# A change to a kernel

A Trainium2 kernel in raw Bass. Each change is traced through the code before it is run; then its result is given, and at the end why.

## The inputs

From the reference program:

~~~python
kernel_name = 'mk_xattn_ffn_d2_seqx_r8_77e9d5'
~~~

The reference program's inputs, by name, type and shape:

~~~text
x: float32 [4, 256, 256]
itok_BxS_13_99985: int32 [4, 256]
ctx_2048: float32 [4, 256, 256]
L0_ffn_weight: bfloat16 [256, 256]
L1_xattn_Wq: float32 [256, 256]
L1_xattn_bq: float32 [256]
L1_xattn_Wkv: float32 [256, 512]
L1_xattn_bkv: float32 [512]
L1_xattn_Wp: float32 [256, 256]
L1_xattn_bp: float32 [256]
L1_ffn_weight: float32 [256, 256]
L1_ffn_bias: float32 [256]
~~~

## The kernel

This version passes the check below. Parts that the changes do not touch are left out, as marked.

~~~python
from contextlib import ExitStack
import concourse.bass as bass
from concourse import mybir
P = 128
F32 = mybir.dt.float32
BF16 = mybir.dt.bfloat16
I16 = mybir.dt.int16
I32 = mybir.dt.int32
ALU = mybir.AluOpType
ACT = mybir.ActivationFunctionType
AX = mybir.AxisListType
EPS = 1e-5
ROUND = 1.5 * 2.0 ** 23
# ... lines 14 to 18 left out
PARTS = 3
def build(nc, x, tok, ctx_in, w8, wq, bq, wkv, bkv, wp, bp, wt, bt, out):
    T = x.shape[0] * x.shape[1]
    D = x.shape[2]
    NT = T // P
    NK = ctx_in.shape[0] * ctx_in.shape[1]
    KT = NK // P
    E = ctx_in.shape[0]
    C = D // P
    H = 16
    HD = D // H
    NP = H // 2
    PER = VOCAB // E
    SCALE = 1.0 / HD ** 0.5
    assert (T, D, NK, E) == (1024, 256, 1024, 4)
    x_v = x.rearrange("b s d -> (b s) d").rearrange("(p t) d -> p t d", t=NT)
    out_v = out.rearrange("b s d -> (b s) d").rearrange("(p t) d -> p t d", t=NT)
    tok_v = tok.rearrange("b s -> (b s)").rearrange("(p t) -> p t", t=NT)
    ctx_v = ctx_in.rearrange("e r d -> (e r) d").rearrange("(r p) d -> p r d", p=P)
    with ExitStack() as st:
        def sb(name, shape, dt=F32):
            return st.enter_context(nc.sbuf_tensor(name, shape, dt))
        def sem(name):
            return st.enter_context(nc.semaphore(name))
        xs = sb("xs", [P, NT, D])
        hs = sb("hs", [P, NT, D])
# ... lines 45 to 50 left out
        wq_s = sb("wq_s", [P, C, D])
        wp_s = sb("wp_s", [P, C, D])
# ... lines 53 to 55 left out
        bq_b = sb("bq_b", [P, D])
        bp_b = sb("bp_b", [P, D])
        bt_b = sb("bt_b", [P, D])
        identf = sb("identf", [P, P])
        identb = sb("identb", [P, P], BF16)
        onesf = sb("onesf", [P, P])
        half = sb("half", [P, NT])
        kv = sb("kv", [P, KT, 2 * D])
        kmax = sb("kmax", [P, KT, H])
        kscale = sb("kscale", [P, KT, H])
        kinv = sb("kinv", [P, KT, H])
# ... lines 67 to 73 stand in the diff
        vdiag = sb("vdiag", [P, C, P])
        vscale = sb("vscale", [P, D])
        vinv = sb("vinv", [P, D])
        vq = sb("vq", [P, KT, D])
# ... lines 78 to 91 left out
        wtT = sb("wtT", [P, C, D])
        stats = sb("stats", [P, NT, 6])
        mv = sb("mv", [P, NT, 2])
        vareps = sb("vareps", [P, NT])
        rstd = sb("rstd", [P, NT])
        nmr = sb("nmr", [P, NT])
        hT = sb("hT", [P, 2, C, P])
# ... lines 99 to 110 left out
        G = 2
        NG = NT // G
        ft = sb("ft", [P, 2, G * D])
        fe = sb("fe", [P, 2, G * D])
# ... lines 115 to 154 stand in the diff
        TRB = [4, 5]
        KVB = [6, 7]
# ... lines 157 to 164 stand in the diff
        idents = sem("idents")
        consts = sem("consts")
        dve_done, act_done, pool_done = sem("dve_done"), sem("act_done"), sem("pool_done")
        ctxT_full, ctxT_d, ctxT_a = sem("ctxT_full"), sem("ctxT_d"), sem("ctxT_a")
        kv_full, kv_ready = sem("kv_full"), sem("kv_ready")
        wide_full, wide_used = sem("wide_full"), sem("wide_used")
        stats_ready, rstd_ready, h_ready = sem("stats_ready"), sem("rstd_ready"), sem("h_ready")
        hT_full, hT_ready = sem("hT_full"), sem("hT_ready")
        z_full, z_sel = sem("z_full"), sem("z_sel")
        sig_ready, gu_ready, guT_full, guT_ready = sem("sig_ready"), sem("gu_ready"), sem("guT_full"), sem("guT_ready")
        y_full, x1_ready = sem("y_full"), sem("x1_ready")
        st2, rstd2, h2_ready = sem("st2"), sem("rstd2"), sem("h2_ready")
        kinv_ready, kn_ready, kround, kd_ready = sem("kinv_ready"), sem("kn_ready"), sem("kround"), sem("kd_ready")
        khi, krest1, kmid, krest2, klo = sem("khi"), sem("krest1"), sem("kmid"), sem("krest2"), sem("klo")
        vmax_ready, vdiag_ready, vinv_ready = sem("vmax_ready"), sem("vdiag_ready"), sem("vinv_ready")
        vn_ready, vals_ready = sem("vn_ready"), sem("vals_ready")
        w_ready = sem("w_ready")
        keysT_full, keysT_ready = sem("keysT_full"), sem("keysT_ready")
        hmax_ready, hinv_ready = sem("hmax_ready"), sem("hinv_ready")
        ft_ready, h8_ready, h8T_full, h8T_ready = sem("ft_ready"), sem("h8_ready"), sem("h8T_full"), sem("h8T_ready")
# ... lines 185 to 197 stand in the diff
        DM = sum(dve_moves(u) for u in range(H))
        AM = H - DM
        def moved(eng, t, u):
            if dve_moves(u):
# ... lines 202 to 223 stand in the diff
            for g in range(2):
                sp.dma_start(ctx[:, 4 * g:4 * g + 4, :], ctx_v[:, 4 * g:4 * g + 4, :]).then_inc(ld_ctx[g], 16)
            sp.dma_start(wkv_s[:, :, :], wkv.rearrange("(c p) n -> p c n", p=P)).then_inc(ld_wkv, 16)
            sp.dma_start(w8_s[:, :, :], w8.rearrange("(c p) n -> p c n", p=P)).then_inc(ld_w8, 16)
            sp.dma_start(wt_s[:, :, :], wt.rearrange("(c p) n -> p c n", p=P)).then_inc(ld_wt, 16)
            sp.dma_start(wq_s[:, :, :], wq.rearrange("(c p) n -> p c n", p=P)).then_inc(ld_wq, 16)
            sp.dma_start(wp_s[:, :, :], wp.rearrange("(c p) n -> p c n", p=P)).then_inc(ld_wp, 16)
            for b_s, b in ((bq_b, bq), (bp_b, bp), (bt_b, bt)):
# ... lines 232 to 238 stand in the diff
            n = [0]
            def step(ins):
                n[0] += 1
                ins.then_inc(pool_done, 1)
                pool.wait_ge(pool_done, n[0])
            g = nc.gpsimd
            g.memset(identf[:, :], 0.0).then_inc(consts, 1)
            g.memset(identb[:, :], 0.0).then_inc(consts, 1)
            g.memset(onesf[:, :], 1.0).then_inc(consts, 1)
            g.memset(half[:, :], -0.5).then_inc(consts, 1)
            pool.wait_ge(consts, 4)
            for m in (identf, identb):
# ... lines 251 to 257 stand in the diff
                step(g.tensor_tensor(nm, mean, rs, ALU.mult))
                g.tensor_scalar(nm, nm, -1.0, None, ALU.mult).then_inc(signal, 1)
            pool.wait_ge(stats_ready, 1)
            inverse_root(mv[:, :, 0], mv[:, :, 1], vareps[:, :], rstd[:, :], nmr[:, :], half[:, :], rstd_ready)
            def keys_and_values(s):
                kk = kv[:, :, 0:D].rearrange("p r (h d) -> p r h d", d=HD)
                def wide(a):
                    return a[:, :, :].unsqueeze(3).broadcast_to([P, KT, H, HD])
                if s == 0:
                    pool.wait_ge(kinv_ready, 1)
                    g.tensor_tensor(kq[:, :, :, :], kk, wide(kinv), ALU.mult).then_inc(kn_ready, 1)
                if s == 1:
                    pool.wait_ge(kround, 1)
                    g.tensor_tensor(krest[:, :, :, :], kq[:, :, :, :], wide(kscale), ALU.mult).then_inc(kd_ready, 1)
                k3 = krest[:, :, :, :].rearrange("p r h d -> p (r h) d")
                if s == 2:
                    pool.wait_ge(khi, 1)
                    g.tensor_tensor(k3, k3, ksplit[:, :, 0, :], ALU.subtract).then_inc(krest1, 1)
                if s == 3:
                    pool.wait_ge(kmid, 1)
                    g.tensor_tensor(k3, k3, ksplit[:, :, 1, :], ALU.subtract).then_inc(krest2, 1)
                if s == 4:
                    pool.wait_ge(vinv_ready, 1)
                    g.tensor_tensor(vq[:, :, :], kv[:, :, D:2 * D],
                                    vinv[:, :].unsqueeze(1).broadcast_to([P, KT, D]), ALU.mult).then_inc(vn_ready, 1)
            for s in range(NT):
                if s < 5:
                    keys_and_values(s)
# ... lines 286 to 339 stand in the diff
            act.dma_start(xs[:, :, :], x_v).then_inc(ld_x, 16)
            act.dma_start(tokens[:, :], tok_v).then_inc(ld_tok, 16)
            act.dma_start(bkv_b[:, :], bkv.partition_broadcast(P)).then_inc(ld_bkv, 16)
            for g in range(2):
                act.wait_ge(ctxT_full, 2 * g + 2)
                a.copy(ctxT[:, 1, 512 * g:512 * g + 512], ps[:, 2 * g + 1, :]).then_inc(ctxT_a, 1)
            act.wait_ge(rstd_ready, 1)
            for t in range(NT):
                a.activation(hs[:, t, :], xs[:, t, :], ACT.Identity, bias=nmr[:, t:t + 1],
                             scale=rstd[:, t:t + 1]).then_inc(h_ready, 1)
            def copy_hT(t):
# ... lines 351 to 353 left out
                a.copy(hT[:, t % 2, :, :], ps[:, TRB[0], 0:D].rearrange("p (c q) -> p c q", c=C)).then_inc(hT_ready, 1)
            def copy_guT(t):
# ... lines 356 to 358 left out
                a.copy(guT[:, t % 2, :, :], ps[:, TRB[1], 0:D].rearrange("p (c q) -> p c q", c=C)).then_inc(guT_ready, 1)
            def second_norm(t):
                act.wait_ge(rstd2, t + 1)
                a.activation(hs[:, t, :], xs[:, t, :], ACT.Identity, bias=nmr[:, t:t + 1],
                             scale=rstd[:, t:t + 1]).then_inc(h2_ready, 1)
            def key_parts(s):
                k3 = krest[:, :, :, :].rearrange("p r h d -> p (r h) d")
                for i, (need, done) in enumerate(((kd_ready, khi), (krest1, kmid), (krest2, klo))):
                    if s == 3 + i:
                        act.wait_ge(need, 1)
                        a.copy(ksplit[:, :, i, :], k3).then_inc(done, 1)
            copy_hT(0)
            for s in range(NT + 1):
# ... lines 372 to 379 left out
                    a.activation(sig[:, s % 2, :], zsel[:, s % 2, :], ACT.Sigmoid).then_inc(sig_ready, 1)
                if s >= 2:
# ... lines 382 to 390 stand in the diff
                    act.wait_ge(h8_ready, g - 1)
                a.activation(ft[:, g % 2, :], hs[:, G * g:G * g + G, :].rearrange("p t d -> p (t d)"), ACT.Copy,
                             scale=hinv[:, 0:1]).then_inc(ft_ready, 1)
            scale_ft(0)
            for g in range(NG):
                if g + 1 < NG:
                    scale_ft(g + 1)
                act.wait_ge(h8T_full, g + 1)
                a.copy(h8T[:, g % 2, :, :].rearrange("p c q -> p (c q)"),
                       ps[:, 6 + g % 2, :].bitcast(BF16)[:, 0:G * D]).then_inc(h8T_ready, 1)
                act.wait_ge(o8_full, g + 1)
# ... lines 402 to 430 stand in the diff
                    act.wait_ge(t_full, i + 1)
                    if i >= 2:
# ... lines 433 to 440 stand in the diff
                    if u >= 1:
# ... lines 442 to 458 stand in the diff
            n = [0]
            def step(ins):
                n[0] += 1
                ins.then_inc(dve_done, 1)
                dve.wait_ge(dve_done, n[0])
            dve.wait_ge(ld_x, 16)
            for t in range(NT):
                last = v.bn_stats(stats[:, t, :], xs[:, t, :])
# ... lines 467 to 484 left out
            for r in range(KT):
                dve.wait_ge(kv_full, r + 1)
                v.tensor_tensor(kv[:, r, :], ps[:, KVB[r % 2], :], bkv_b[:, :], ALU.add).then_inc(kv_ready, 1)
# ... lines 488 to 504 left out
            def background(s):
                if s == 0:
                    v.tensor_reduce(vmax[:, :], kv[:, :, D:2 * D].rearrange("p r c -> p c r"), AX.X, ALU.max,
                                    apply_absolute_value=True).then_inc(vmax_ready, 1)
                    dve.wait_ge(ld_w8, 16)
                    v.tensor_reduce(wamax[:, :], w8_s[:, :, :], AX.XY, ALU.max,
                                    apply_absolute_value=True).then_inc(w_ready, 1)
# ... lines 512 to 522 left out
                if s == 2:
                    wide_wait()
                    wide_free(v.tensor_copy(vscale[:, :], ps[:, 7, 0:D]))
                    v.reciprocal(vinv[:, :], vscale[:, :]).then_inc(vinv_ready, 1)
                if s == 3:
                    wide_wait()
                    wide_free(v.tensor_reduce(w1[:, 0:1], ps[0:1, 7, 0:P], AX.X, ALU.max))
                    v.tensor_scalar(w1[:, 1:2], w1[:, 0:1], 1.0 / E4M3_MAX, 1e-12, ALU.mult, ALU.max).then_inc(w_ready, 1)
# ... lines 531 to 536 left out
                if s == 5:
# ... lines 538 to 541 left out
                    v.tensor_scalar(vals[:, :, :], vq[:, :, :], ROUND, ROUND, ALU.add, ALU.subtract).then_inc(vals_ready, 1)
                if s == 6:
                    dve.wait_ge(ld_wt, 16)
                    step(v.tensor_reduce(thr[:, :], wt_s[:, :, :], AX.X, ALU.add, apply_absolute_value=True))
                    v.tensor_scalar(nthr[:, :], thr[:, :], 1.0 / D, -0.7, ALU.mult, ALU.mult)
                    step(v.tensor_scalar(thr[:, :], thr[:, :], 1.0 / D, 0.7, ALU.mult, ALU.mult))
                    for c in range(C):
                        last = v.tensor_scalar(wlow[:, c, :], wt_s[:, c, :], nthr[:, c:c + 1], None, ALU.is_lt)
                    step(last)
                    for c in range(C):
# ... lines 552 to 557 stand in the diff
            def largest_h(t):
                dve.wait_ge(h2_ready, t + 1)
                v.tensor_reduce(hmax[:, t:t + 1], hs[:, t, :], AX.X, ALU.max,
                                apply_absolute_value=True).then_inc(hmax_ready, 1)
            def add_experts(t):
                dve.wait_ge(y_full, t + 1)
                for e in range(E):
                    step(v.scalar_tensor_tensor(xs[:, t, :], Y[:, e, :], mask[:, e, t:t + 1], xs[:, t, :],
                                                ALU.mult, ALU.add))
                step(v.bn_stats(stats[:, t, :], xs[:, t, :]))
                v.bn_aggr(mv[:, t, :], stats[:, t, :]).then_inc(st2, 1)
            for s in range(NT + 1):
                if s < NT:
# ... lines 571 to 573 left out
                    for e in range(1, E):
                        ins = v.scalar_tensor_tensor(zs, Z[:, e, :], mask[:, e, s:s + 1], zs, ALU.mult, ALU.add)
# ... lines 576 to 579 left out
                    v.tensor_tensor(zz[:, s % 2, :], zs, zs, ALU.mult).then_inc(dve_done, 1)
# ... lines 581 to 585 left out
                    v.tensor_tensor(gu[:, s % 2, :], zz[:, s % 2, :], sig[:, s % 2, :], ALU.mult).then_inc(gu_ready, 1)
# ... lines 587 to 589 left out
                    largest_h(s - 3)
                if s < NT:
# ... lines 592 to 597 stand in the diff
            wide_free(v.tensor_reduce(h1[:, 0:1], ps[0:1, 7, 0:P], AX.X, ALU.max))
            v.tensor_scalar(h1[:, 1:2], h1[:, 0:1], 1.0 / E4M3_MAX, 1e-12, ALU.mult, ALU.max).then_inc(hmax_ready, 1)
            wide_wait()
            wide_free(v.tensor_copy(hscale[:, :], ps[:, 7, 0:1]))
            v.tensor_tensor(sab[:, :], hscale[:, :], w8scale[:, :], ALU.mult)
            v.reciprocal(hinv[:, :], hscale[:, :]).then_inc(hinv_ready, 1)
            def add_o8(g):
                dve.wait_ge(o8_ready, g + 1)
                xg = xs[:, G * g:G * g + G, :].rearrange("p t d -> p (t d)")
                v.tensor_tensor(xg, xg, o8[:, g % 2, :], ALU.add).then_inc(x2_ready, 1)
            for g in range(NG):
                dve.wait_ge(ft_ready, g + 1)
                if g >= 2:
                    dve.wait_ge(h8T_full, g - 1)
                fp8_round(ft[:, g % 2, :], fe[:, g % 2, :], h8[:, g % 2, :], h8_ready)
# ... lines 613 to 645 stand in the diff
                if i >= 4:
                    dve.wait_ge(bias_ready, i - 3)
                v.tensor_reduce(nmax[:, u % 4:u % 4 + 1],
                                     ps[:, 2 * (i % NS):2 * (i % NS) + 2, :].rearrange("p a n -> p (a n)"),
                                     AX.X, ALU.max, negate=True).then_inc(max_ready, 1)
            def head_move(t, u):
                if dve_moves(u):
                    i = t * H + u
                    dve.wait_ge(t_full, i + 1)
                    if i >= 2:
# ... lines 656 to 692 stand in the diff
                    if u >= 2:
# ... lines 694 to 719 stand in the diff
            pe.wait_ge(idents, 2)
            for g in range(2):
                pe.wait_ge(ld_ctx[g], 16)
                for c in range(C):
                    for r in range(4):
                        last = m.transpose(ps[:, 2 * g + c, r * P:(r + 1) * P], ctx[:, 4 * g + r, c * P:(c + 1) * P],
                                           identf[:, :])
# ... lines 727 to 812 left out
            pe.wait_ge(consts, 6)
            pe.wait_ge(guT_ready, NT)
            k4 = ksplit[:, :, :, :].rearrange("p (r j a) s d -> p r j (a s d)", r=KT, a=2)
# ... lines 816 to 821 stand in the diff
            pe.wait_ge(hmax_ready, NT + 1)
            pe.wait_ge(wide_used, 6)
            m.transpose(ps[0:1, 7, 0:P], hmax1[:, 0:1], identf[:, :]).then_inc(wide_full, 1)
            pe.wait_ge(hmax_ready, NT + 2)
            m.matmul(ps[:, 7, 0:1], onesf[0:1, :], h1[:, 1:2], start=True, stop=True).then_inc(wide_full, 1)
            pe.wait_ge(wide_used, 8)
            for g in range(NG):
# ... lines 829 to 832 left out
                for c in range(G * C):
                    last = m.transpose(h8t[:, c * P:(c + 1) * P], h8[:, g % 2, c * P:(c + 1) * P], identb[:, :])
                last.then_inc(h8T_full, 1)
                pe.wait_ge(h8T_ready, g + 1)
                if g >= 2:
                    pe.wait_ge(o8_ready, g - 1)
                for i in range(G):
                    for c in range(C):
# ... lines 841 to 881 stand in the diff
                i = t * H + u
                pe.wait_ge(exp_done, i + 1)
                if i >= 1:
                    moved(pe, *divmod(i - 1, H))
                for k in range(KT):
                    last = m.transpose(T_all[:, k * P:(k + 1) * P], prob[:, u % 2, k * P:(k + 1) * P].bitcast(BF16), identb[:, :])
# ... lines 888 to 909 stand in the diff
                for u in range(H):
                    turn(t, u)
                    if u + NS < H:
                        scores(t, u + NS)
                    elif t + 1 < NT:
                        scores(t + 1, u + NS - H)
                    if u >= 1:
# ... lines 917 to 934 stand in the diff
    import numpy as np
    import concourse.bacc as bacc
# ... lines 937 to 939 left out
    for name in _NAMES:
        a = np.ascontiguousarray(inputs[name])
        arrays[f"in_{name}"] = a
        args.append(nc.dram_tensor(f"in_{name}", a.shape, mybir.dt.from_np(a.dtype), kind="ExternalInput").ap())
# ... lines 944 to 948 left out
~~~

## The check

Each version is built for the chip and then run in the instruction-level simulator with its race detector on. The run must end, and the outputs must be finite and agree with the reference within bounds. A version can fail by a data race, a semaphore race, a deadlock, NaN or inf, wrong values, a read of memory that it has not written, or a refusal by the build. The simulator fills memory that was never written with NaN and refuses most reads of bytes that still belong to an earlier tile.

## Change 1, to the kernel above

~~~diff
--- before.py
+++ after.py
@@ -67,7 +67,7 @@
         kq = sb("kq", [P, KT, H, HD])
         krest = sb("krest", [P, KT, H, HD])
         ksplit = sb("ksplit", [P, KT * H, 4, HD], BF16)
-        keysT = sb("keysT", [P, NP, NK], BF16)
+        keysT = sb("keysT", [P, H, NK], BF16)
         vmax = sb("vmax", [P, D])
         vmaxT = sb("vmaxT", [P, C])
         vscT = sb("vscT", [P, C])
@@ -115,40 +115,24 @@
         h8 = sb("h8", [P, 2, G * D], BF16)
         h8T = sb("h8T", [P, 2, G * C, P], BF16)
         o8 = sb("o8", [P, 2, G * D], BF16)
-        pst = sb("pst", [P, 6])
-        pmv = sb("pmv", [P, 2])
-        pve = sb("pve", [P, 1])
-        prs = sb("prs", [P, 1])
-        pnm = sb("pnm", [P, 1])
-        h3 = sb("h3", [P, D])
-        h3T = sb("h3T", [P, C, P])
-        qraw = sb("qraw", [P, D])
-        qmax = sb("qmax", [P, H])
-        qscale = sb("qscale", [P, 2, H])
-        qinv = sb("qinv", [P, H])
-        qn = sb("qn", [P, D])
-        qsplit = sb("qsplit", [P, H, 4, HD], BF16)
-        qT = sb("qT", [P, NP, P], BF16)
+        qraw = kq
+        qmax = sb("qmax", [P, NT, H])
+        qscale = sb("qscale", [P, NT, H])
+        qinv = sb("qinv", [P, NT, H])
+        qint = sb("qint", [P, NT, NP, 2, HD], BF16)
+        qT = kv[:, :, :].bitcast(BF16).rearrange("p t (j q) -> p t j q", q=P)
         nmax = sb("nmax", [P, 4])
         ebias = sb("ebias", [P, 4])
+        qcur = sb("qcur", [P, H])
         prob = sb("prob", [P, 2, NK], I16)
         probT = sb("probT", [P, 2, KT, P], BF16)
-        lsum = sb("lsum", [P, H])
+        lsum = sb("lsum", [P, NT, H])
         linv = sb("linv", [P, H])
-        att0 = sb("att0", [P, D])
-        att = sb("att", [P, D])
-        attT = sb("attT", [P, C, P])
-        x3b = sb("x3b", [P, D])
-        x3 = sb("x3", [P, D])
-        ost = sb("ost", [P, 6])
-        omv = sb("omv", [P, 2])
-        ove = sb("ove", [P, 1])
-        ors = sb("ors", [P, 1])
-        onm = sb("onm", [P, 1])
-        h4 = sb("h4", [P, D])
-        h4T = sb("h4T", [P, C, P])
-        x4b = sb("x4b", [P, D])
-        x4 = sb("x4", [P, D])
+        att = krest[:, :, :, :].rearrange("p t h d -> p t (h d)")
+        attT = sb("attT", [P, 2, C, P])
+        h4 = sb("h4", [P, 2, D])
+        x4b = sb("x4b", [P, 2, D])
+        x4 = vq
         ps = st.enter_context(nc.psum_tensor("ps", [P, 8, 512], F32))
         Z = ps[:, 0:2, :].rearrange("p a (e d) -> p (a e) d", d=D)
         Y = ps[:, 2:4, :].rearrange("p a (e d) -> p (a e) d", d=D)
@@ -157,8 +141,6 @@
         NS = 3
         T_all = ps[:, 6, :].bitcast(BF16)
         PV = ps[:, 7, 0:D]
-        MISC = ps[:, 7, D:2 * D]
-        MISCB = MISC.bitcast(BF16)
         ld_ctx = [sem("ld_ctx0"), sem("ld_ctx1")]
         ld_x, ld_tok, ld_wkv, ld_bkv = sem("ld_x"), sem("ld_tok"), sem("ld_wkv"), sem("ld_bkv")
         ld_w8, ld_wt, ld_wq, ld_wp, ld_b = sem("ld_w8"), sem("ld_wt"), sem("ld_wq"), sem("ld_wp"), sem("ld_b")
@@ -185,13 +167,14 @@
         o8_full, o8_ready, x2_ready = sem("o8_full"), sem("o8_ready"), sem("x2_ready")
         s_full, bias_ready, exp_done = sem("s_full"), sem("bias_ready"), sem("exp_done")
         t_full, t_used_d, t_used_a, pv_done = sem("t_full"), sem("t_used_d"), sem("t_used_a"), sem("pv_done")
-        q_stats, h3_ready, qraw_ready, qn_ready, q_ready = (
-            sem("q_stats"), sem("h3_ready"), sem("qraw_ready"), sem("qn_ready"), sem("q_ready"))
-        misc_full, misc_used = sem("misc_full"), sem("misc_used")
-        att0_ready, att_ready, x3_ready, h4_ready, x4_ready = (
-            sem("att0_ready"), sem("att_ready"), sem("x3_ready"), sem("h4_ready"), sem("x4_ready"))
-        x3b_ready, x4b_ready = sem("x3b_ready"), sem("x4b_ready")
-        linv_ready, max_ready = sem("linv_ready"), sem("max_ready")
+        st3, rstd3, h3_ready = sem("st3"), sem("rstd3"), sem("h3_ready")
+        h3T_full, h3T_ready, q_full, qraw_ready = sem("h3T_full"), sem("h3T_ready"), sem("q_full"), sem("qraw_ready")
+        qinv_ready, qn_ready, qint_ready = sem("qinv_ready"), sem("qn_ready"), sem("qint_ready")
+        qT_full, qT_a, qT_d, qcur_ready = sem("qT_full"), sem("qT_a"), sem("qT_d"), sem("qcur_ready")
+        att_ready, attT_full, attT_ready, proj_full = sem("att_ready"), sem("attT_full"), sem("attT_ready"), sem("proj_full")
+        st4, rstd4, h4_ready, h4T_full, h4T_ready = sem("st4"), sem("rstd4"), sem("h4_ready"), sem("h4T_full"), sem("h4T_ready")
+        tern_full, x3b_ready, x4b_ready, x4_ready = sem("tern_full"), sem("x3b_ready"), sem("x4b_ready"), sem("x4_ready")
+        max_ready, keysT2, scaled_wp = sem("max_ready"), sem("keysT2"), sem("scaled_wp")
         stored = sem("stored")
         def dve_moves(u):
             return u % 8 in (0, 2, 4, 6, 7)
@@ -202,22 +185,6 @@
                 eng.wait_ge(t_used_d, t * DM + sum(dve_moves(i) for i in range(u + 1)))
             else:
                 eng.wait_ge(t_used_a, t * AM + sum(not dve_moves(i) for i in range(u + 1)))
-        MISC_PER = 8
-        def misc_no(kind, t):
-            order = {"q2": 1, "attT": 2, "proj": 3, "h4T": 4, "tern": 5, "h3T": 6, "q": 7, "q1": 8}
-            if kind in ("h3T", "q", "q1"):
-                t = t - 1
-            if kind in ("attT", "proj", "h4T", "tern"):
-                t = t + 1
-            k = order[kind]
-            if t == -1:
-                return k - 5
-            if t == 0:
-                return 3 + (1 if k == 1 else k - 4)
-            if t == NT:
-                return 3 + 4 + 8 * (NT - 2) + 5 + k - 1
-            return 3 + 4 + 8 * (t - 1) + k
-        AT = {"q2": 1, "attT": 3, "proj": 4, "h4T": 6, "tern": 7, "h3T": 8, "q": 9, "q1": 12}
         block = st.enter_context(nc.Block())
         @block.sync
         def _(sp):
@@ -232,7 +199,7 @@
                 sp.dma_start(b_s[:, :], b.partition_broadcast(P)).then_inc(ld_b, 16)
             for t in range(NT):
                 sp.wait_ge(x4_ready, t + 1)
-                sp.dma_start(out_v[:, t, :], x4[:, :]).then_inc(stored, 16)
+                sp.dma_start(out_v[:, t, :], x4[:, t, :]).then_inc(stored, 16)
             sp.wait_ge(stored, 16 * NT)
         @block.gpsimd
         def _(pool):
@@ -251,7 +218,7 @@
                 g.affine_select(out=m[:, :], in_=m[:, :], compare_op=ALU.not_equal, fill=1.0, base=0,
                                 pattern=[[-1, P]], channel_multiplier=1).then_inc(idents, 1)
             g.memset(ksplit[:, :, PARTS, :], 0.0).then_inc(consts, 1)
-            g.memset(qsplit[:, :, PARTS, :], 0.0).then_inc(consts, 1)
+            g.memset(keysT[:, :, :].bitcast(F32), 0.0).then_inc(consts, 1)
             def inverse_root(mean, var, ve, rs, nm, h, signal):
                 step(g.tensor_scalar(ve, var, EPS, None, ALU.add))
                 step(g.tensor_tensor(rs, ve, h, ALU.pow))
@@ -286,54 +253,36 @@
                 pool.wait_ge(st2, s + 1)
                 inverse_root(mv[:, s, 0:1], mv[:, s, 1:2], vareps[:, s:s + 1], rstd[:, s:s + 1],
                              nmr[:, s:s + 1], half[:, 0:1], rstd2)
-            def prepare(t):
-                pool.wait_ge(q_stats, t + 1)
-                inverse_root_h(pmv, pve, prs, pnm)
-                g.tensor_scalar(h3[:, :], xs[:, t, :], prs[:, 0:1], pnm[:, 0:1], ALU.mult, ALU.add).then_inc(h3_ready, 1)
-            def inverse_root_h(m, ve, rs, nm):
-                step(g.tensor_scalar(ve[:, :], m[:, 1:2], EPS, None, ALU.add))
-                step(g.tensor_tensor(rs[:, :], ve[:, :], half[:, 0:1], ALU.pow))
-                step(g.tensor_tensor(nm[:, :], m[:, 0:1], rs[:, :], ALU.mult))
-                step(g.tensor_scalar(nm[:, :], nm[:, :], -1.0, None, ALU.mult))
-            def prepare_q(t):
-                pool.wait_ge(qraw_ready, t + 1)
-                g.tensor_tensor(qn[:, :].rearrange("p (h d) -> p h d", d=HD),
-                                qraw[:, :].rearrange("p (h d) -> p h d", d=HD),
-                                qinv[:, :].unsqueeze(2).broadcast_to([P, H, HD]), ALU.mult).then_inc(qn_ready, 1)
-            def finish(t):
-                if t >= 1:
-                    pool.wait_ge(x3_ready, t)
-                g.tensor_tensor(x3b[:, :], xs[:, t, :], bp_b[:, :], ALU.add).then_inc(x3b_ready, 1)
-                pool.wait_ge(att0_ready, t + 1)
-                g.tensor_tensor(att[:, :], att0[:, :], vscale[:, :], ALU.mult).then_inc(att_ready, 1)
-            def finish_norm(t):
-                pool.wait_ge(x3_ready, t + 1)
-                inverse_root_h(omv, ove, ors, onm)
-                step(g.tensor_scalar(h4[:, :], x3[:, :], ors[:, 0:1], onm[:, 0:1], ALU.mult, ALU.add))
-                g.tensor_tensor(x4b[:, :], x3[:, :], bt_b[:, :], ALU.add).then_inc(h4_ready, 1)
+            def norm(t, need, signal):
+                pool.wait_ge(need, t + 1)
+                inverse_root(mv[:, t, 0:1], mv[:, t, 1:2], vareps[:, t:t + 1], rstd[:, t:t + 1],
+                             nmr[:, t:t + 1], half[:, 0:1], signal)
+            for t in range(NT):
+                norm(t, st3, rstd3)
+            pool.wait_ge(qinv_ready, 1)
+            g.tensor_tensor(qraw[:, NT // 2:, :, :], qraw[:, NT // 2:, :, :],
+                            qinv[:, NT // 2:, :].unsqueeze(3).broadcast_to([P, NT // 2, H, HD]),
+                            ALU.mult).then_inc(qn_ready, 1)
             def exp_bias(t, u):
                 i = t * H + u
                 pool.wait_ge(max_ready, i + 1)
                 if i >= 4:
                     pool.wait_ge(exp_done, i - 3)
-                g.tensor_scalar(ebias[:, u % 4:u % 4 + 1], nmax[:, u % 4:u % 4 + 1], qscale[:, t % 2, u:u + 1],
+                g.tensor_scalar(ebias[:, u % 4:u % 4 + 1], nmax[:, u % 4:u % 4 + 1], qcur[:, u:u + 1],
                                 LN255, ALU.mult, ALU.add).then_inc(bias_ready, 1)
-            pool.wait_ge(ld_b, 48)
-            prepare(0)
-            prepare_q(0)
-            for t in range(NT):
+            for t in range(NT):
+                step(g.tensor_copy(qcur[:, :], qscale[:, t, :]))
                 for u in range(H):
                     exp_bias(t, u)
-                    if t >= 1 and u == 1:
-                        finish(t - 1)
-                    if t >= 1 and u == AT["proj"] + 1:
-                        finish_norm(t - 1)
-                    if t < NT - 1 and u == 6:
-                        prepare(t + 1)
-                    if t < NT - 1 and u == AT["q"] + 1:
-                        prepare_q(t + 1)
-            finish(NT - 1)
-            finish_norm(NT - 1)
+            pool.wait_ge(ld_b, 48)
+            for t in range(NT):
+                step(g.tensor_tensor(xs[:, t, :], xs[:, t, :], bp_b[:, :], ALU.add))
+            pool.sem_inc(x3b_ready, 1)
+            for t in range(NT):
+                norm(t, st4, rstd4)
+                if t >= 2:
+                    pool.wait_ge(x4_ready, t - 1)
+                g.tensor_tensor(x4b[:, t % 2, :], xs[:, t, :], bt_b[:, :], ALU.add).then_inc(x4b_ready, 1)
         @block.scalar
         def _(act):
             a = nc.scalar
@@ -382,9 +331,10 @@
                     second_norm(s - 2)
                 key_parts(s)
             second_norm(NT - 1)
+            act.wait_ge(consts, 6)
             for j in range(NP):
                 act.wait_ge(keysT_full, j + 1)
-                a.copy(keysT[:, j, :], ps[:, 4 + j % 2, :].bitcast(BF16)).then_inc(keysT_ready, 1)
+                a.copy(keysT[0:64, 2 * j, :], ps[0:64, 4 + j % 2, :].bitcast(BF16)).then_inc(keysT_ready, 1)
             act.wait_ge(hinv_ready, 1)
             def scale_ft(g):
                 if g >= 2:
@@ -402,29 +352,29 @@
                 if g >= 2:
                     act.wait_ge(x2_ready, g - 1)
                 a.activation(o8[:, g % 2, :], ps[:, g % 2, :], ACT.Copy, scale=sab[:, 0:1]).then_inc(o8_ready, 1)
-            def copy_misc(kind, t, dst, src):
-                act.wait_ge(misc_full, misc_no(kind, t))
-                a.copy(dst, src).then_inc(misc_used, 1)
-            def from_misc(kind, t):
-                if kind == "h3T":
-                    copy_misc(kind, t, h3T[:, :, :].rearrange("p c q -> p (c q)"), MISC)
-                if kind == "attT":
-                    copy_misc(kind, t, attT[:, :, :].rearrange("p c q -> p (c q)"), MISC)
-                if kind == "h4T":
-                    copy_misc(kind, t, h4T[:, :, :].rearrange("p c q -> p (c q)"), MISC)
-                if kind in ("q1", "q2"):
-                    lo = 0 if kind == "q1" else NP // 2
-                    copy_misc(kind, t, qT[:, lo:lo + NP // 2, :].rearrange("p j q -> p (j q)"), MISCB)
+            def third_norm(t):
+                act.wait_ge(rstd3, t + 1)
+                a.activation(hs[:, t, :], xs[:, t, :], ACT.Identity, bias=nmr[:, t:t + 1],
+                             scale=rstd[:, t:t + 1]).then_inc(h3_ready, 1)
+            third_norm(0)
+            for t in range(NT):
+                if t + 1 < NT:
+                    third_norm(t + 1)
+                act.wait_ge(h3T_full, t + 1)
+                if t >= 2:
+                    act.wait_ge(q_full, t - 1)
+                a.copy(hT[:, t % 2, :, :].rearrange("p c q -> p (c q)"), ps[:, t % 2, 0:D]).then_inc(h3T_ready, 1)
+            for t in range(0, NT, 2):
+                act.wait_ge(qT_full, t + 1)
+                a.copy(qT[:, t, :, :].rearrange("p j q -> p (j q)"), ps[:, t, :].bitcast(BF16)).then_inc(qT_a, 1)
             def head_exp(t, u):
                 act.wait_ge(bias_ready, t * H + u + 1)
                 i = t * H + u
                 if i >= 2:
                     act.wait_ge(t_full, i - 1)
-                if t >= 1 and u == 0:
-                    act.wait_ge(linv_ready, t)
                 a.activation(prob[:, u % 2, :], ps[:, 2 * (i % NS):2 * (i % NS) + 2, :].rearrange("p a n -> p (a n)"),
-                             ACT.Exp, bias=ebias[:, u % 4:u % 4 + 1], scale=qscale[:, t % 2, u:u + 1],
-                             accum_out=lsum[:, u:u + 1]).then_inc(exp_done, 1)
+                             ACT.Exp, bias=ebias[:, u % 4:u % 4 + 1], scale=qscale[:, t, u:u + 1],
+                             accum_out=lsum[:, t, u:u + 1]).then_inc(exp_done, 1)
             def head_move(t, u):
                 if not dve_moves(u):
                     i = t * H + u
@@ -433,8 +383,6 @@
                         act.wait_ge(pv_done, i - 1)
                     a.copy(probT[:, u % 2, :, :].rearrange("p k q -> p (k q)"),
                            T_all.bitcast(I16)).then_inc(t_used_a, 1)
-            from_misc("h3T", 0)
-            from_misc("q1", 0)
             for t in range(NT):
                 for u in range(H):
                     head_exp(t, u)
@@ -442,17 +390,31 @@
                         head_move(t, u - 1)
                     elif t >= 1:
                         head_move(t - 1, H - 1)
-                    for kind, at in AT.items():
-                        if at == u:
-                            if kind == "q2":
-                                from_misc(kind, t)
-                            elif kind in ("attT", "h4T") and t >= 1:
-                                from_misc(kind, t - 1)
-                            elif kind in ("h3T", "q1") and t < NT - 1:
-                                from_misc(kind, t + 1)
             head_move(NT - 1, H - 1)
-            from_misc("attT", NT - 1)
-            from_misc("h4T", NT - 1)
+            def copy_attT(t):
+                act.wait_ge(attT_full, t + 1)
+                if t >= 2:
+                    act.wait_ge(proj_full, t - 1)
+                a.copy(attT[:, t % 2, :, :].rearrange("p c q -> p (c q)"), ps[:, t % 2, 0:D]).then_inc(attT_ready, 1)
+            def fourth_norm(t):
+                act.wait_ge(rstd4, t + 1)
+                if t >= 2:
+                    act.wait_ge(h4T_full, t - 1)
+                a.activation(h4[:, t % 2, :], xs[:, t, :], ACT.Identity, bias=nmr[:, t:t + 1],
+                             scale=rstd[:, t:t + 1]).then_inc(h4_ready, 1)
+            def copy_h4T(t):
+                act.wait_ge(h4T_full, t + 1)
+                if t >= 2:
+                    act.wait_ge(tern_full, t - 1)
+                a.copy(hT[:, t % 2, :, :].rearrange("p c q -> p (c q)"), ps[:, 4 + t % 2, 0:D]).then_inc(h4T_ready, 1)
+            copy_attT(0)
+            for t in range(NT + 1):
+                if t + 1 < NT:
+                    copy_attT(t + 1)
+                if t < NT:
+                    fourth_norm(t)
+                if t >= 1:
+                    copy_h4T(t - 1)
         @block.vector
         def _(dve):
             v = nc.vector
@@ -552,6 +514,11 @@
                         last = v.scalar_tensor_tensor(wtern[:, c, :], wt_s[:, c, :], thr[:, c:c + 1], wlow[:, c, :],
                                                       ALU.is_gt, ALU.subtract)
                     last.then_inc(w_ready, 1)
+                if s == 6:
+                    dve.wait_ge(ld_wp, 16)
+                    for c in range(C):
+                        last = v.tensor_scalar(wp_s[:, c, :], wp_s[:, c, :], vscT[:, c:c + 1], None, ALU.mult)
+                    last.then_inc(scaled_wp, 1)
                 if s == 7:
                     wide_wait()
                     wide_free(v.tensor_copy(wtT[:, :, :].rearrange("p c n -> p (c n)"), ps[:, 7, :]))
@@ -592,6 +559,10 @@
                     background(s)
             largest_h(NT - 2)
             largest_h(NT - 1)
+            dve.wait_ge(consts, 6)
+            for j in range(NP):
+                dve.wait_ge(keysT_full, j + 1)
+                v.tensor_copy(keysT[64:128, 2 * j + 1, :], ps[64:128, 4 + j % 2, :].bitcast(BF16)).then_inc(keysT2, 1)
             dve.wait_ge(hmax_ready, NT)
             v.tensor_reduce(hmax1[:, :], hmax[:, :], AX.X, ALU.max).then_inc(hmax_ready, 1)
             wide_wait()
@@ -613,33 +584,38 @@
                 if g >= 1:
                     add_o8(g - 1)
             add_o8(NG - 1)
-            def q_norm(t):
-                if t >= 1:
-                    dve.wait_ge(h3_ready, t)
-                else:
-                    dve.wait_ge(x2_ready, NG)
-                step(v.bn_stats(pst[:, :], xs[:, t, :]))
-                v.bn_aggr(pmv[:, :], pst[:, :]).then_inc(q_stats, 1)
-            def q_quant(t):
-                dve.wait_ge(misc_full, misc_no("q", t))
-                if t >= 1:
-                    dve.wait_ge(qn_ready, t)
-                v.tensor_tensor(qraw[:, :], MISC, bq_b[:, :], ALU.add).then_inc(misc_used, 1)
-                dve.wait_ge(misc_used, misc_no("q", t))
-                step(v.tensor_reduce(qmax[:, :], qraw[:, :].rearrange("p (h d) -> p h d", d=HD), AX.X, ALU.max,
-                                     apply_absolute_value=True))
-                step(v.tensor_scalar(qmax[:, :], qmax[:, :], SCALE / 127.0, 1e-8, ALU.mult, ALU.max))
-                v.tensor_copy(qscale[:, t % 2, :], qmax[:, :])
-                step(v.reciprocal(qinv[:, :], qmax[:, :]))
-                v.tensor_scalar(qinv[:, :], qinv[:, :], SCALE, None, ALU.mult).then_inc(qraw_ready, 1)
-            def q_round(t):
-                dve.wait_ge(qn_ready, t + 1)
-                if t >= 1:
-                    dve.wait_ge(misc_full, misc_no("q2", t - 1))
-                qv = qn[:, :].rearrange("p (h d) -> p h d", d=HD)
-                step(v.tensor_scalar(qv, qv, ROUND, ROUND, ALU.add, ALU.subtract))
-                v.tensor_copy(qsplit[:, :, 0:PARTS, :],
-                              qv.unsqueeze(2).broadcast_to([P, H, PARTS, HD])).then_inc(q_ready, 1)
+            def q_stats(t):
+                step(v.bn_stats(stats[:, t, :], xs[:, t, :]))
+                v.bn_aggr(mv[:, t, :], stats[:, t, :]).then_inc(st3, 1)
+            dve.wait_ge(x2_ready, NG)
+            q_stats(0)
+            q_stats(1)
+            for t in range(NT):
+                if t + 2 < NT:
+                    q_stats(t + 2)
+                dve.wait_ge(q_full, t + 1)
+                v.tensor_tensor(qraw[:, t, :, :].rearrange("p h d -> p (h d)"), ps[:, 2 + t % 2, 0:D], bq_b[:, :],
+                                ALU.add).then_inc(qraw_ready, 1)
+            dve.wait_ge(qraw_ready, NT)
+            step(v.tensor_reduce(qmax[:, :, :], qraw[:, :, :, :], AX.X, ALU.max, apply_absolute_value=True))
+            step(v.tensor_scalar(qscale[:, :, :], qmax[:, :, :], SCALE / 127.0, 1e-8, ALU.mult, ALU.max))
+            step(v.reciprocal(qinv[:, :, :], qscale[:, :, :]))
+            step(v.tensor_scalar(qinv[:, :, :], qinv[:, :, :], SCALE, None, ALU.mult).then_inc(qinv_ready, 1)
+                 if False else v.tensor_scalar(qinv[:, :, :], qinv[:, :, :], SCALE, None, ALU.mult))
+            v.sem_inc(qinv_ready, 1)
+            h2 = NT // 2
+            step(v.tensor_tensor(qraw[:, 0:h2, :, :], qraw[:, 0:h2, :, :],
+                                 qinv[:, 0:h2, :].unsqueeze(3).broadcast_to([P, h2, H, HD]), ALU.mult))
+            for half_no in range(2):
+                if half_no == 1:
+                    dve.wait_ge(qn_ready, 1)
+                part = slice(half_no * h2, (half_no + 1) * h2)
+                v.tensor_scalar(qint[:, part, :, :, :].rearrange("p t j a d -> p (t j a d)"),
+                                qraw[:, part, :, :].rearrange("p t h d -> p (t h d)"), ROUND, ROUND,
+                                ALU.add, ALU.subtract).then_inc(qint_ready, 1)
+            for t in range(1, NT, 2):
+                dve.wait_ge(qT_full, t + 1)
+                v.tensor_copy(qT[:, t, :, :].rearrange("p j q -> p (j q)"), ps[:, t, :].bitcast(BF16)).then_inc(qT_d, 1)
             def head_max(t, u):
                 i = t * H + u
                 dve.wait_ge(s_full, i + 1)
@@ -656,37 +632,13 @@
                         dve.wait_ge(pv_done, i - 1)
                     v.tensor_copy(probT[:, u % 2, :, :].rearrange("p k q -> p (k q)"),
                                   T_all.bitcast(I16)).then_inc(t_used_d, 1)
-            def invert_sums(t):
+            def divide(t):
                 dve.wait_ge(exp_done, (t + 1) * H)
-                v.reciprocal(linv[:, :], lsum[:, :]).then_inc(linv_ready, 1)
-            def divide(t):
-                dve.wait_ge(linv_ready, t + 1)
+                step(v.reciprocal(linv[:, :], lsum[:, t, :]))
                 dve.wait_ge(pv_done, (t + 1) * H)
-                if t >= 1:
-                    dve.wait_ge(att_ready, t)
-                v.tensor_tensor(att0[:, :].rearrange("p (h d) -> p h d", d=HD),
+                v.tensor_tensor(att[:, t, :].rearrange("p (h d) -> p h d", d=HD),
                                 PV.rearrange("p (h d) -> p h d", d=HD),
-                                linv[:, :].unsqueeze(2).broadcast_to([P, H, HD]), ALU.mult).then_inc(att0_ready, 1)
-            def add_proj(t):
-                dve.wait_ge(misc_full, misc_no("proj", t))
-                dve.wait_ge(x3b_ready, t + 1)
-                if t >= 1:
-                    dve.wait_ge(h4_ready, t)
-                v.tensor_tensor(x3[:, :], MISC, x3b[:, :], ALU.add).then_inc(misc_used, 1)
-                dve.wait_ge(misc_used, misc_no("proj", t))
-                step(v.bn_stats(ost[:, :], x3[:, :]))
-                v.bn_aggr(omv[:, :], ost[:, :]).then_inc(x3_ready, 1)
-            def add_tern(t):
-                dve.wait_ge(misc_full, misc_no("tern", t))
-                dve.wait_ge(h4_ready, t + 1)
-                if t >= 1:
-                    dve.wait_ge(stored, 16 * t)
-                v.tensor_tensor(x4[:, :], MISC, x4b[:, :], ALU.add).then_inc(misc_used, 1)
-                dve.wait_ge(misc_used, misc_no("tern", t))
-                v.sem_inc(x4_ready, 1)
-            q_norm(0)
-            q_quant(0)
-            q_round(0)
+                                linv[:, :].unsqueeze(2).broadcast_to([P, H, HD]), ALU.mult).then_inc(att_ready, 1)
             for t in range(NT):
                 for u in range(H):
                     head_max(t, u)
@@ -694,26 +646,26 @@
                         head_move(t, u - 2)
                     elif t >= 1:
                         head_move(t - 1, H - 2 + u)
-                    if u == 0 and t >= 1:
-                        invert_sums(t - 1)
                     if u == 1 and t >= 1:
                         divide(t - 1)
-                    if u == AT["proj"] + 1 and t >= 1:
-                        add_proj(t - 1)
-                    if u == AT["tern"] + 1 and t >= 1:
-                        add_tern(t - 1)
-                    if u == 6 and t < NT - 1:
-                        q_norm(t + 1)
-                    if u == AT["q"] + 1 and t < NT - 1:
-                        q_quant(t + 1)
-                    if u == AT["q"] + 2 and t < NT - 1:
-                        q_round(t + 1)
             head_move(NT - 1, H - 2)
             head_move(NT - 1, H - 1)
-            invert_sums(NT - 1)
             divide(NT - 1)
-            add_proj(NT - 1)
-            add_tern(NT - 1)
+            def add_proj(t):
+                dve.wait_ge(proj_full, t + 1)
+                dve.wait_ge(x3b_ready, 1)
+                step(v.tensor_tensor(xs[:, t, :], ps[:, 2 + t % 2, 0:D], xs[:, t, :], ALU.add))
+                step(v.bn_stats(stats[:, t, :], xs[:, t, :]))
+                v.bn_aggr(mv[:, t, :], stats[:, t, :]).then_inc(st4, 1)
+            def add_tern(t):
+                dve.wait_ge(tern_full, t + 1)
+                dve.wait_ge(x4b_ready, t + 1)
+                v.tensor_tensor(x4[:, t, :], ps[:, 6 + t % 2, 0:D], x4b[:, t % 2, :], ALU.add).then_inc(x4_ready, 1)
+            for t in range(NT + 1):
+                if t < NT:
+                    add_proj(t)
+                if t >= 1:
+                    add_tern(t - 1)
         @block.tensor
         def _(pe):
             m = nc.tensor
@@ -816,6 +768,7 @@
             for j in range(NP):
                 if j >= 2:
                     pe.wait_ge(keysT_ready, j - 1)
+                    pe.wait_ge(keysT2, j - 1)
                 for r in range(KT):
                     last = m.transpose(ps[:, 4 + j % 2, :].bitcast(BF16)[:, r * P:(r + 1) * P], k4[:, r, j, :], identb[:, :])
                 last.then_inc(keysT_full, 1)
@@ -841,41 +794,42 @@
                         last = m.matmul(ps[:, g % 2, i * D:(i + 1) * D], h8T[:, g % 2, i * C + c, :], w8T[:, c, :],
                                         start=(c == 0), stop=(c == C - 1))
                 last.then_inc(o8_full, 1)
-            pending = [0]
-            def into_misc(kind, t):
-                k = misc_no(kind, t)
-                if k >= 2:
-                    pe.wait_ge(misc_used, k - 1)
-                if kind in ("h3T", "attT", "h4T"):
-                    src, need = {"h3T": (h3, h3_ready), "attT": (att, att_ready), "h4T": (h4, h4_ready)}[kind]
-                    pe.wait_ge(need, t + 1)
-                    for c in range(C):
-                        last = m.transpose(MISC[:, c * P:(c + 1) * P], src[:, c * P:(c + 1) * P], identf[:, :])
-                elif kind in ("q", "proj", "tern"):
-                    src, w = {"q": (h3T, wq_s), "proj": (attT, wp_s), "tern": (h4T, wtT)}[kind]
-                    for c in range(C):
-                        last = m.matmul(MISC, src[:, c, :], w[:, c, :], start=(c == 0), stop=(c == C - 1))
-                else:
-                    pe.wait_ge(q_ready, t + 1)
-                    lo = 0 if kind == "q1" else NP // 2
-                    for j in range(NP // 2):
-                        last = m.transpose(MISCB[:, j * P:(j + 1) * P],
-                                           qsplit[:, 2 * (lo + j):2 * (lo + j) + 2, :, :].rearrange("p a s d -> p (a s d)"),
-                                           identb[:, :])
-                last.then_inc(misc_full, 1)
-                pending[0] = k
+            pe.wait_ge(ld_wq, 16)
+            pe.wait_ge(keysT_ready, NP)
+            pe.wait_ge(keysT2, NP)
+            pe.wait_ge(o8_ready, NG)
+            def norm_T(t, src, bank, need, full):
+                pe.wait_ge(need, t + 1)
+                for c in range(C):
+                    last = m.transpose(ps[:, bank, c * P:(c + 1) * P], src[:, c * P:(c + 1) * P], identf[:, :])
+                last.then_inc(full, 1)
+            def product(t, lhs, w, bank, need, full):
+                pe.wait_ge(need, t + 1)
+                for c in range(C):
+                    last = m.matmul(ps[:, bank, 0:D], lhs[:, c, :], w[:, c, :], start=(c == 0), stop=(c == C - 1))
+                last.then_inc(full, 1)
+            norm_T(0, hs[:, 0, :], 0, h3_ready, h3T_full)
+            for t in range(NT):
+                if t + 1 < NT:
+                    if t >= 1:
+                        pe.wait_ge(h3T_ready, t)
+                    norm_T(t + 1, hs[:, t + 1, :], (t + 1) % 2, h3_ready, h3T_full)
+                if t >= 2:
+                    pe.wait_ge(qraw_ready, t - 1)
+                product(t, hT[:, t % 2, :, :], wq_s, 2 + t % 2, h3T_ready, q_full)
+            pe.wait_ge(qraw_ready, NT)
+            for t in range(NT):
+                pe.wait_ge(qint_ready, 1 + t // (NT // 2))
+                for j in range(NP):
+                    q3 = qint[:, t, j, :, :].unsqueeze(2).broadcast_to([P, 2, 4, HD])
+                    last = m.transpose(ps[:, t, :].bitcast(BF16)[:, j * P:(j + 1) * P], q3, identb[:, :])
+                last.then_inc(qT_full, 1)
             def scores(t, u):
                 i = t * H + u
                 if i >= NS:
                     pe.wait_ge(exp_done, i - NS + 1)
-                if u == 0:
-                    pe.wait_ge(misc_used, misc_no("q1", t))
-                if u == H // 2:
-                    pe.wait_ge(misc_used, misc_no("q2", t))
-                lo = 64 * (u % 2)
-                rows = slice(lo, lo + PARTS * HD)
                 for b in range(2):
-                    last = m.matmul(ps[:, 2 * (i % NS) + b, :], qT[rows, u // 2, :], keysT[rows, u // 2, 512 * b:512 * b + 512],
+                    last = m.matmul(ps[:, 2 * (i % NS) + b, :], qT[:, t, u // 2, :], keysT[:, u, 512 * b:512 * b + 512],
                                     start=True, stop=True)
                 last.then_inc(s_full, 1)
             def turn(t, u):
@@ -888,22 +842,15 @@
                 last.then_inc(t_full, 1)
             def weigh(t, u):
                 moved(pe, t, u)
-                pe.wait_ge(misc_used, pending[0])
                 if u == 0 and t >= 1:
-                    pe.wait_ge(att0_ready, t)
+                    pe.wait_ge(att_ready, t)
                 for k in range(KT):
                     last = m.matmul(PV[:, u * HD:(u + 1) * HD], probT[:, u % 2, k, :], vals[:, k, u * HD:(u + 1) * HD],
                                     start=(k == 0), stop=(k == KT - 1))
                 last.then_inc(pv_done, 1)
-            pe.wait_ge(ld_wq, 16)
-            pe.wait_ge(ld_wp, 16)
             pe.wait_ge(vals_ready, 1)
-            pe.wait_ge(keysT_ready, NP)
-            pe.wait_ge(o8_ready, NG)
-            pe.wait_ge(wide_used, 8)
-            into_misc("h3T", 0)
-            into_misc("q", 0)
-            into_misc("q1", 0)
+            pe.wait_ge(qT_a, NT // 2)
+            pe.wait_ge(qT_d, NT // 2)
             for u in range(NS):
                 scores(0, u)
             for t in range(NT):
@@ -917,18 +864,25 @@
                         weigh(t, u - 1)
                     elif t >= 1:
                         weigh(t - 1, H - 1)
-                    for kind, at in AT.items():
-                        if at == u:
-                            if kind == "q2":
-                                into_misc(kind, t)
-                            elif kind in ("attT", "proj", "h4T", "tern"):
-                                if t >= 1:
-                                    into_misc(kind, t - 1)
-                            elif t < NT - 1:
-                                into_misc(kind, t + 1)
             weigh(NT - 1, H - 1)
-            for kind in ("attT", "proj", "h4T", "tern"):
-                into_misc(kind, NT - 1)
+            pe.wait_ge(scaled_wp, 1)
+            norm_T(0, att[:, 0, :], 0, att_ready, attT_full)
+            for t in range(NT + 1):
+                if t < NT:
+                    if t + 1 < NT:
+                        if t >= 1:
+                            pe.wait_ge(attT_ready, t)
+                        norm_T(t + 1, att[:, t + 1, :], (t + 1) % 2, att_ready, attT_full)
+                    if t >= 2:
+                        pe.wait_ge(st4, t - 1)
+                    product(t, attT[:, t % 2, :, :], wp_s, 2 + t % 2, attT_ready, proj_full)
+                if t >= 1:
+                    if t >= 3:
+                        pe.wait_ge(h4T_ready, t - 2)
+                    norm_T(t - 1, h4[:, (t - 1) % 2, :], 4 + (t - 1) % 2, h4_ready, h4T_full)
+                    if t >= 3:
+                        pe.wait_ge(x4_ready, t - 2)
+                    product(t - 1, hT[:, (t - 1) % 2, :, :], wtT, 6 + (t - 1) % 2, h4T_ready, tern_full)
 _NAMES = ["x", "itok_BxS_13_99985", "ctx_2048", "L0_ffn_weight", "L1_xattn_Wq", "L1_xattn_bq", "L1_xattn_Wkv",
           "L1_xattn_bkv", "L1_xattn_Wp", "L1_xattn_bp", "L1_ffn_weight", "L1_ffn_bias"]
 def kernel(**inputs):
~~~

### Trace

1. Hunks in order.
 - `keysT` grows from `[P, NP, NK]` to `[P, H, NK]`.
 - Many per-tile buffers go. `qraw = kq`, `qT` is a view of `kv`, `att` a view of `krest`, and `x4 = vq`. `qint`, `qcur` and per-tile `qscale`, `qinv`, `lsum` are new.
 - `MISC` (half of bank 7) and its numbering go. New semaphores include `st3`, `q_full`, `qinv_ready`, `keysT2` and `scaled_wp`.
 - SP stores `x4[:, t, :]`.
 - Pool: memset of `keysT` instead of `qsplit`; norms per phase; a multiply of half of `qraw`; a `qcur` copy; `wait_ge(ld_b, 48)` moves behind the attention loop.
 - ACT: copies the lower half of keysT; third and fourth norms; copies of qT, attT, h4T.
 - DVE: scales `wp_s`; copies the upper half of keysT; query phase, `divide`, `add_proj`, `add_tern`.
 - PE: phases in place of `into_misc`; `scores` contracts over 128 rows.

2. Keys. Rows 0:64 of head 2j come from ACT and rows 64:128 of head 2j+1 from DVE; the other rows hold the memset zeros. Both copies follow `wait_ge(consts, 6)`, and the increments are 4 + 2 = 6. `qT` rows are 64a + 16s + d. The fourth slot s=3 of q is nonzero now, but `ksplit[:, :, PARTS, :]` is 0, so it adds nothing. ACT and DVE read one bank at once, on partitions 0-63 and 64-127. The Trainium skill's PSUM page says that different quadrants of one bank may be accessed together. Reuse at j=2 waits for `keysT_ready` and `keysT2` at 1. Closed.

3. Aliases. Is `kq` still read when `qraw` is written? Pool's read of `kq` increments `kd_ready`, which ACT waits for in `key_parts`; later ACT copies h3T, PE makes the product, and DVE waits for `q_full`. Closed. `kv` under `qT`: the last large read is Pool's `vn_ready`, at s=4, long before the `st3` norms that Pool runs after it and that `qT_full` depends on. `krest` under `att`: ACT's `klo` copy precedes its exps on the FIFO, and `divide` waits for `exp_done`. `vq` under `x4`: DVE's own read increments `vals_ready`, PE waits for that, and `add_tern` waits for `tern_full`. Closed.

4. Query phase waits. t=0: PE transposes `hs[:, 0, :]` into bank 0 after `h3_ready` 1, ACT copies to `hT[:, 0]`, and PE writes bank 2 and increments `q_full`. t=2: PE waits for `qraw_ready` 1 before bank 2 again. t=7: bank 3 waits for 6. Buffers and banks close.

5. Operands of the DVE line: `v.tensor_tensor(qraw[:, t, :, :]..., ps[:, 2 + t % 2, 0:D], bq_b[:, :], ALU.add)`. It has one PSUM input, so it is legal. Who writes `bq_b`? SP does, with `sp.dma_start(b_s[:, :], b.partition_broadcast(P)).then_inc(ld_b, 16)`, the first of three increments. Who waits for `ld_b` ahead of this read? Before the change Pool did, with `pool.wait_ge(ld_b, 48)` ahead of `prepare(0)`. That reached DVE by `h3_ready`, PE's transpose, the "q" product and `misc_full`.

6. After the change the only printed wait is `pool.wait_ge(ld_b, 48)` behind all 128 `exp_bias` calls. The first read of `bq_b` lies far earlier, in the query phase. Following DVE's chain backwards at t=0: `q_full` 1 comes from PE, which waited for `ld_wq` 16 and `h3T_ready`; that comes from ACT after `rstd3`, from Pool after `st3`, from DVE after `x2_ready`. None of these passes `ld_b`.

7. Could `ld_wq` order it? SP issues wq, then wp, then the bias loads. `ld_wq` at 16 says that wq landed, and wq is issued before bq. DVE's `ld_wp` wait also concerns an earlier DMA. The Trainium skill's DMA page says that DMAs through the same engine are not ordered and that the completion semaphore is the order an author has. In time the load is probably done long before, but nothing orders it. Some lines of DVE, ACT and PE are left out; a wait for `ld_b` there would close this. The printed old wait on Pool was the one that served all three biases, so this stays open as a finding.

8. The other two biases: `bp_b` is read by Pool directly after `wait_ge(ld_b, 48)`, and `bt_b` by Pool later still. Both closed.

9. Quantising. `qscale` is max·SCALE/127 floored at 1e-8, and `qinv` is SCALE over it, as in the old formula. The line with `if False else` evaluates only its second operation; `v.sem_inc(qinv_ready, 1)` follows a step. Pool scales tiles 4-7, DVE tiles 0-3; `qint_ready` 1 and 2 match `1 + t // (NT // 2)`. `qT_a` and `qT_d` reach 4 each. Closed.

10. Attention. Is there a cycle at t=1, u=1? DVE runs `head_move(0, 15)`, then `divide(0)` waits for `pv_done` 16, which PE gives in `weigh(0, 15)` during its u=0 trip. PE's `weigh(1, 0)` waits for `att_ready` 1 in the u=2 trip's predecessor chain or later, as `u >= 1` places it at u=1. There PE's `turn(1, 1)` first needs `moved(1, 0)`, which DVE does at u=2 after `divide(0)`; `s_full` for (1, 2) was issued in trip (0, 15). No cycle. `qcur` is copied with a step before use.

11. Correction to step 10: `weigh(1, 0)` is issued in PE's u=1 trip itself, after `turn(1, 1)`; the order found is the same.

12. Tail. `wp_s` rows c·128+p are multiplied by `vscT[:, c:c + 1]`, replacing the multiply of att by `vscale`; the writer of `vscT` is in left-out lines. At t=3 PE waits for `st4` 2 for bank 3, `h4T_ready` 1 for bank 4 and `x4_ready` 1 for bank 6. ACT's `fourth_norm(2)` waits for `h4T_full` 1, and Pool's `x4b` for t=2 waits for `x4_ready` 1. At t=8 only the tern part runs. Bank 7 is rewritten at t=2 after `h4T_ready` 2, which follows DVE's `add_proj(1)`, behind the last `divide` on its FIFO. No cycle.

13. Space: `keysT` adds 16384 bytes, the other new buffers 12352, and the removed ones give back 17816, for a growth of 10920 bytes per partition. The total needs left-out declarations, so a small chance of refusal remains.

14. Ranking. The one ordering found missing is DVE's read of `bq_b` against its load: the moved `ld_b` wait leaves it uncovered on every schedule, whatever the actual timing. A refusal for space is possible but not shown. Values and progress look right. The forecast is that the race detector reports the `bq_b` load against the add into `qraw`.

Verdict before the run: it fails with a data race (chance of passing: 12 in 100).

### Result

The version was refused by the build.

~~~text
AssertionError: matmul: the stationary operand (lhsT) lowers to [[2048, 128], [16, 2], [0, 4], [1, 16]], which must be a [K, M] pattern with exactly one free dimension (got 4 dims including the partition dim); slice or rearrange lhsT so its free dims merge (the compiler back end: "RHS AP can only have one free dimension")
  line 900, in kernel: build(nc, *args, out)
  line 669, in build: @block.tensor
  line 825, in _: last = m.transpose(ps[:, t, :].bitcast(BF16)[:, j * P:(j + 1) * P], q3, identb[:, :])
~~~

## Trying a fix

The message refuses `m.transpose(..., q3, identb[:, :])`: the transposed input is the stationary operand. `q3` broadcasts `qint[:, t, j, :, :]`, so its free dims are [16, 2], [0, 4], [1, 16]; the zero step cannot merge with its neighbours, and one free dim is required. The change set this off by replacing the stored copies of `qsplit` with a broadcast. A repair can store the copies. `ksplit` has room without new space: 128 x 4 x 16 elements, and NT·NP·2 = 128. Its last readers, the keysT transposes, precede `keysT_full` NP, for which DVE waits. Its zero fourth slot stays, and `k4[:, t, j, :]` already lowers as a stationary operand. No other printed stationary operand is broadcast. Steps 5 to 7's uncovered read of `bq_b` gets its `ld_b` wait too.

~~~diff
--- before.py
+++ after.py
@@ -120,5 +120,4 @@
         qscale = sb("qscale", [P, NT, H])
         qinv = sb("qinv", [P, NT, H])
-        qint = sb("qint", [P, NT, NP, 2, HD], BF16)
         qT = kv[:, :, :].bitcast(BF16).rearrange("p t (j q) -> p t j q", q=P)
         nmax = sb("nmax", [P, 4])
@@ -589,4 +588,5 @@
                 v.bn_aggr(mv[:, t, :], stats[:, t, :]).then_inc(st3, 1)
             dve.wait_ge(x2_ready, NG)
+            dve.wait_ge(ld_b, 48)
             q_stats(0)
             q_stats(1)
@@ -611,7 +611,8 @@
                     dve.wait_ge(qn_ready, 1)
                 part = slice(half_no * h2, (half_no + 1) * h2)
-                v.tensor_scalar(qint[:, part, :, :, :].rearrange("p t j a d -> p (t j a d)"),
-                                qraw[:, part, :, :].rearrange("p t h d -> p (t h d)"), ROUND, ROUND,
-                                ALU.add, ALU.subtract).then_inc(qint_ready, 1)
+                qv = qraw[:, part, :, :].rearrange("p t h d -> p (t h) d")
+                step(v.tensor_scalar(qv, qv, ROUND, ROUND, ALU.add, ALU.subtract))
+                v.tensor_copy(ksplit[:, half_no * h2 * H:(half_no + 1) * h2 * H, 0:PARTS, :],
+                              qv.unsqueeze(2).broadcast_to([P, h2 * H, PARTS, HD])).then_inc(qint_ready, 1)
             for t in range(1, NT, 2):
                 dve.wait_ge(qT_full, t + 1)
@@ -822,6 +823,5 @@
                 pe.wait_ge(qint_ready, 1 + t // (NT // 2))
                 for j in range(NP):
-                    q3 = qint[:, t, j, :, :].unsqueeze(2).broadcast_to([P, 2, 4, HD])
-                    last = m.transpose(ps[:, t, :].bitcast(BF16)[:, j * P:(j + 1) * P], q3, identb[:, :])
+                    last = m.transpose(ps[:, t, :].bitcast(BF16)[:, j * P:(j + 1) * P], k4[:, t, j, :], identb[:, :])
                 last.then_inc(qT_full, 1)
             def scores(t, u):
~~~

The stationary operand becomes 128 adjacent elements, and rows 64a + 16s + d match `keysT`. Rounding in place and then copying repeats the old `q_round`; `qint_ready` still reaches 1 and 2, and dropping `qint` gives back 4096 bytes. SP issues the three bias loads unconditionally, so the wait for 48 ends. Remaining risks are later faults that the refusal hid, in the aliases or the two-engine reads of one PSUM bank. A pass is more likely than not. Chance of passing: 77 in 100.

The patched version failed with a data race.

~~~text
RaceCondition: Single-core race (core 0)
WRITE(qcur) without proper synchronization with prior op READ(qcur) which is Pool instruction #102, but this WRITE is only synchronized with Pool instructions through #101.
Prior Instruction I-281 :  PL TensorScalarPtr wait:S[exp_done]>=10 out=[dt.float32@ebias_set+1:[[4, 128], [1, 1]]] in=[dt.float32@nmax_set+1:[[4, 128], [1, 1]], dt.float32@qcur_set+13:[[16, 128], [1, 1]], 5.541263545158426] op0=AluOpType.mult reverse0=False op1=AluOpType.add reverse1=False apply_transpose=False is_tensor_scalar_addr=False is_scalar_tensor_tensor=False is_tensor_tensor_scan=False negate_second_output=False  update:S[bias_ready]++1
Current Instruction I-288 :  PL TensorCopy out=[dt.float32@qcur_set:[[16, 128], [1, 16]]] in=[dt.float32@qscale_set+16:[[128, 128], [1, 16]]]  update:S[pool_done]++1
~~~

### A second try, on top of the first

The first fault is gone: the build accepts `k4[:, t, j, :]`, and the run passes the query phase into the attention loop. A second fault, hidden until now, shows. The prior read is I-281, Pool's `exp_bias` at i=13: its wait is `exp_done` 10 = i - 3. The current write is I-288, the `qcur` copy for t=1, which the change added. Pool's last wait there, `max_ready` 16, leads through `s_full` 16 to PE's `exp_done` 13 and so to `bias_ready` 13, which covers reads through i=12, #101. Reads at i=13 to 15 remain unordered, because `step` waits only after its instruction, so step 10's check was short. The copy needs a wait for `bias_ready` t·H, which counts exactly the reads of earlier tiles. `linv`, also one buffer, is ordered through `att_ready` and PE.

~~~diff
--- before.py
+++ after.py
@@ -271,4 +271,6 @@
                                 LN255, ALU.mult, ALU.add).then_inc(bias_ready, 1)
             for t in range(NT):
+                if t >= 1:
+                    pool.wait_ge(bias_ready, t * H)
                 step(g.tensor_copy(qcur[:, :], qscale[:, t, :]))
                 for u in range(H):
~~~

At tile t Pool has already issued t·H calls of `exp_bias`, each with one increment, so the wait ends without any later work and adds no cycle. Later increments of `bias_ready` follow it on Pool, so its count cannot race. What stays unproven by a run is the rest of the attention loop and the tail. Their reuse of `attT`, `h4`, `hT`, `x4b` and the banks is covered by printed waits, which makes a pass likely. Chance of passing: 83 in 100.

The patched version passed the check.

The pass confirms that the two tries together build and run clean; neither was run on a chip. The patch cures both faults for the check. It gives up the compact `qint`, and each later `qcur` copy now waits for the reads before it. I-281 and I-288 both name all 128 partitions, so each Pool core finishes its own share of the read before it starts its share of the write. The second try's wait therefore answers the check, and no run shows that a chip needs it. The `ld_b` wait was never tested alone. One correction to the second cause: Pool's last wait before I-288 is `exp_done` 12; `max_ready` 16 is the wait before it.

## Why change 1 failed

The deciding rule comes from the message: a stationary operand must be a [K, M] pattern with one free dimension. The Trainium skill's TensorE page gives a transpose as `out = in.T @ identity`, which makes the data the operand under that rule. Before the change the copies were stored, and `rearrange("p a s d -> p (a s d)")` merged them into one run.

The second fault has its own rule, which the message shows for Pool: in this check, a Pool write to a buffer needs a wait or an explicit drain that covers Pool's own earlier reads of it. The message does not extend this to every pair: DVE's printed `nthr` line reads `thr`, the next DVE instruction itself reads and rewrites that same `thr` in place with no wait between them, and that kernel passes. Before the change no `qcur` existed; `exp_bias` read `qscale[:, t % 2, u:u + 1]` directly.

On a chip. The build refuses this version, so no program exists and nothing reaches a chip.

The trace in hindsight. Step 9 quoted `1 + t // (NT // 2)` from the query transpose and closed the phase, but never formed the access pattern of `q3`. Step 5 tested the operands of DVE's add only, and no step tested those of the new transpose. Step 2 reasoned about the values in the repeated fourth slot, and no step asked whether PE accepts such a broadcast view as its stationary operand.

Steps 5 to 7 on `bq_b` hold against the printed lines. The patched version adds `dve.wait_ge(ld_b, 48)` before the query phase, so it does not have that gap; whether the race detector would have reported it was not run. Step 14 ranked that race first, although a refusal at build precedes any simulation.

Step 10 checked that `qcur` is written before it is read, but not that the last reads of one tile end before the next copy. Step 14 therefore missed an ordering that the first try's run reported. Step 10 also placed `weigh(1, 0)` loosely, and step 11 corrected it. The sums in step 13 recount correctly: 16384 + 12352 − 17816 = 10920.

To carry over. When a change gives the input of a PE transpose or lhsT a new view, such as a `broadcast_to`, write out its step and count pairs and check that the free dims merge into one.
